# A change to a kernel

A Trainium2 kernel in raw Bass. Each change is traced through the code before it is run; then its result is given, and at the end why.

## The inputs

From the reference program:

~~~python
kernel_name = 'mk_seq_postln_d2_jaxref_r8_1966e7'
~~~

The reference program's inputs, by name, type and shape:

~~~text
L0_attn_x: float32 [16, 256, 128]
L0_attn_wq: float32 [128, 128]
L0_attn_wk: float32 [128, 128]
L0_attn_wv: float32 [128, 128]
L0_attn_wo: float32 [128, 128]
L0_ffn_Wfc_s: float32 [128, 512]
L0_ffn_bfc_s: float32 [512]
L0_ffn_Wproj_s: float32 [512, 128]
L0_ffn_bproj_s: float32 [128]
L0_ffn_Wr: float32 [128, 8]
L0_ffn_Wfc: float32 [8, 128, 512]
L0_ffn_bfc: float32 [8, 512]
L0_ffn_Wproj: float32 [8, 512, 128]
L0_ffn_bproj: float32 [8, 128]
L1_attn_Wq: float32 [128, 1024]
L1_attn_bq: float32 [1024]
L1_attn_Wk: float32 [128, 1024]
L1_attn_bk: float32 [1024]
L1_attn_Wv: float32 [128, 1024]
L1_attn_bv: float32 [1024]
L1_attn_Wo: float32 [1024, 128]
L1_attn_bo: float32 [128]
L1_ffn_ln_gamma: float32 [128]
L1_ffn_ln_beta: float32 [128]
L1_ffn_fc1_q: int32 [128, 512]
L1_ffn_fc1_scales: float32 [1, 512]
L1_ffn_fc1_bias: float32 [512]
L1_ffn_fc2_q: int32 [512, 128]
L1_ffn_fc2_scales: float32 [4, 128]
L1_ffn_fc2_bias: float32 [128]
~~~

## The kernel

This version passes the check below. Parts that the changes do not touch are left out, as marked.

~~~python
from contextlib import ExitStack
import numpy as np
import concourse.bass as bass
from concourse import mybir
F32 = mybir.dt.float32
BF16 = mybir.dt.bfloat16
F32R = mybir.dt.float32r
I32 = mybir.dt.int32
ALU = mybir.AluOpType
ACT = mybir.ActivationFunctionType
AX = mybir.AxisListType
P = 128
D = 128
B, S = 16, 256
N = B * S
NT = N // P
TPB = S // P
H0, DK0 = 16, 8
NS = 3
SLOTS = 6
KST = SLOTS * DK0
VW = 32
NE, HID = 8, 512
EXP = NE + 1
HC = HID // P
H1, DH1 = 16, 64
BLK = 512
NBLK = N // BLK
TBK = BLK // P
EPS = 1e-5
BIG = -1e30
UNITS = 12
GRP = 4
HG = 4
GATE_STEPS = 24
class Batch:
    def __init__(self, quad, rem, of=4, total=B):
        self.quad, self.rem, self.of, self.total = quad, rem, of, total
    def plus(self, k):
        r = self.rem + k
        return Batch(self.quad + r // self.of, r % self.of, self.of, self.total)
    def count(self, per, k=0):
        return self.quad * (self.of * per) + (self.rem * per + k)
    def fixed(self):
        return isinstance(self.quad, int)
    def index(self):
        return self.of * self.quad + self.rem if self.fixed() else None
    def valid(self):
        return not self.fixed() or 0 <= self.index() < self.total
def over_blocks(eng, step):
    step(0)
    with eng.Fori(1, NBLK) as n:
        step(n)
    step(NBLK)
def has(n):
    return not isinstance(n, int) or 0 <= n < NBLK
def wait(eng, sem, value):
    if not isinstance(value, int) or value > 0:
        eng.wait_ge(sem, value)
def over_sequences(eng, first, step):
    for b in range(first, 2):
        step(Batch(b // 4, b % 4))
    loops = (B - 4) // 4
    with eng.Fori(0, loops) as i:
        for r in range(4):
            step(Batch(i, 2 + r).plus(0))
    for b in range(2 + 4 * loops, B + 1):
        step(Batch(b // 4, b % 4))
def over_pairs(eng, step):
    for n in range(-2, 2):
        step(Batch(n // 2, n % 2, 2, NBLK))
    loops = (NBLK - 4) // 2
    with eng.Fori(0, loops) as i:
        for k in range(2, 4):
            step(Batch(i, 0, 2, NBLK).plus(k))
    for n in range(2 + 2 * loops, NBLK + 1):
        step(Batch(n // 2, n % 2, 2, NBLK))
def expert(k):
    return (k + 1) % EXP
def build(nc, t):
    ctx = ExitStack()
    with ctx:
        def sb(name, shape, dt=F32):
            return ctx.enter_context(nc.sbuf_tensor(name, shape, dt))
        def sem(name):
            return ctx.enter_context(nc.semaphore(name))
        bank = [ctx.enter_context(nc.psum_tensor(f"bank{i}", [P, 512], F32)) for i in range(8)]
        X = sb("X", [P, NT, D])
        XT = sb("XT", [P, N])
# ... lines 90 to 98 left out
        a0 = sb("a0", [P, 6, D])
        rope = sb("rope", [P, 2, S])
        identf = sb("identf", [P, P])
        identb = sb("identb", [P, P], BF16)
        maskb = sb("maskb", [P, P], BF16)
        oneh = sb("oneh", [P, H0, P], BF16)
        dtab = sb("dtab", [P, S])
        rank = sb("rank", [P, NE])
        wr = sb("wr", [P, NE])
        arenaA = sb("arenaA", [P, 8192])
        arenaB = sb("arenaB", [P, 6144])
        ET = sb("ET", [P, UNITS, 512])
        arenaC = sb("arenaC", [P, 2 * TPB * H1 * DH1])
        Vc = arenaC[:, :].rearrange("p (r t h d) -> p r t h d", r=2, t=TPB, h=H1)
        def carve(arena):
            at = [0]
            def piece(words, dt=F32):
                at[0] += words
                ap = arena[:, at[0] - words:at[0]]
                return ap if dt is F32 else ap.bitcast(dt)
            return piece
        pieceC, pieceB = carve(arenaC), carve(arenaB)
        piece2 = carve(arenaA)
        gate = piece2(NT * 32).rearrange("p (n e) -> p n e", e=32)
        gateT = piece2(NBLK * P).rearrange("p (n t) -> p n t", t=P)
        probs, ge, wt, sel1, sel2, prb2 = (piece2(NT * NE).rearrange("p (n e) -> p n e", e=NE) for _ in range(6))
        gmax, gsum, grec, top1, top2, wmax, wmax2, tsum, trec = (piece2(NT) for _ in range(9))
        hid = arenaB[:, :].rearrange("p (r c t) -> p r c t", r=3, c=HC)
        gb = piece2(TBK * EXP).rearrange("p (n e) -> p n e", e=EXP)
        gTb = piece2(P)
        b2 = piece2(TBK * D).rearrange("p (i d) -> p i d", d=D)
        QK = arenaA[:, :].rearrange("p (r k c t) -> p r k c t", r=2, k=2, c=8)
        pieceB3 = carve(arenaB)
        attT = pieceB3(8 * S).rearrange("p (c t) -> p c t", c=8)
        num = pieceB3(8 * S).rearrange("p (c t) -> p c t", c=8)
        den3, rec3 = pieceB3(S), pieceB3(S)
        PRODUCTS = ((0, 0), (0, 1), (1, 0))
        spread = pieceB3(8 * P).rearrange("p (c n) -> p c n", c=8)
        def unit3(j):
            half, k = divmod(j, 6)
            u = k // 2
            return half, k % 2, u, range(4 * half, 4 * half + 4) if u == 2 else range(4 * half + 2 * u, 4 * half + 2 * u + 2)
        def weights3(pair, odd, k):
            half, q = divmod(pair, 4)
            if k == 0:
                return ET[:, 6 * half + 2 * (q // 2) + odd, (q % 2) * S:(q % 2 + 1) * S]
            return ET[:, 6 * half + 4 + odd, q * P:(q + 1) * P]
        den_step = sem("den_step")
        spread_ready = sem("spread_ready")
        ones3 = sb("ones3", [P, HG, 32])
        pieceB4 = carve(arenaB)
        hT = pieceB4(2 * BLK).rearrange("p (r t) -> p r t", r=2)
        yT = pieceB4(2 * HC * BLK).rearrange("p (r c t) -> p r c t", r=2, c=HC)
        xn2 = pieceB4(BLK).rearrange("p (t d) -> p t d", d=D)
        f1 = sb("f1", [P, HID])
        f2 = sb("f2", [P, HC, D])
# ... lines 155 to 161 left out
        fd = pieceC4(2 * HID).rearrange("p (a n) -> p a n", a=2)
        pieceD4 = carve(arenaC)
        base4 = pieceD4(2 * BLK).rearrange("p (r t d) -> p r t d", r=2, d=D)
        yo = pieceD4(BLK).rearrange("p (t d) -> p t d", d=D)
        half_bias = pieceD4(D)
        bst4 = sb("bst4", [P, TBK, 6])
        mv4 = sb("mv4", [P, TBK, 2])
        veps4 = sb("veps4", [P, TBK])
        rstd4 = sb("rstd4", [P, TBK])
        stack = arenaA[:, :].bitcast(BF16).rearrange("p (r k h t) -> p r k h t", r=4, k=2, h=8)
        xb = pieceC(2 * S).rearrange("p (r t) -> p r t", r=2)
        ropet = pieceC(4 * S).rearrange("p (k a t) -> p k a t", k=2, a=2)
        qk = pieceC(2 * S).rearrange("p (k t) -> p k t", k=2)
        rem1 = pieceC(2 * S).rearrange("p (k t) -> p k t", k=2)
        parts = pieceC(NS * S, BF16).rearrange("p (s k t) -> p s k t", s=NS, k=2)
        V0 = pieceB(4 * TPB * H0 * VW).rearrange("p (r t h d) -> p r t h d", r=4, t=TPB, h=H0)
        av0 = pieceB(2 * 512).rearrange("p (a n) -> p a n", a=2)
        nm = sb("nm", [P, TPB, H0])
        nmr = sb("nmr", [P, TPB, H0])
# ... lines 181 to 185 left out
        yres = sb("yres", [P, TBK, D])
        bst = sb("bst", [P, TBK, 6])
        mv = sb("mv", [P, TBK, 2])
        veps = sb("veps", [P, TBK])
        rstd = sb("rstd", [P, TBK])
        mhalf = sb("mhalf", [P, TBK])
        epsc = sb("epsc", [P, TBK])
        beat = sb("beat", [P, UNITS + 1])
        xn = sb("xn", [P, TBK, D])
        with ExitStack() as stage2:
            w1 = stage2.enter_context(nc.sbuf_tensor("w1", [P, EXP, HID], F32))
            w2 = stage2.enter_context(nc.sbuf_tensor("w2", [P, EXP, HC, D], F32))
        wide = H1 * DH1
        wqkv0 = sb("wqkv0", [P, 3, wide], F32R)
        spread_r = sb("spread_r", [P, 8, P], F32R)
        wqkv = [wqkv0, sb("wqkv1", [P, 3, wide], F32R)]
        xt3 = sb("xt3", [P, 2, 2, S], F32R)
        recs = sb("recs", [P, 2, S], F32R)
        scr = nc.dram_tensor("scr", (2, 2, NS, DK0, H0, S), BF16).ap()
        a0_in = sem("a0_in")
        rope_in = sem("rope_in")
        w_in = sem("w_in")
        wr_in = sem("wr_in")
        x_in = sem("x_in")
        xb_in = [sem("xb_in0"), sem("xb_in1")]
        w1_in = sem("w1_in")
        w3_in = sem("w3_in")
        w4_in = sem("w4_in")
# ... lines 214 to 222 left out
        max_ready = sem("max_ready")
# ... lines 224 to 227 left out
        sc_ready = sem("sc_ready")
        exp_done = sem("exp_done")
        sel_done = sem("sel_done")
        av_ready = sem("av_ready")
# ... lines 232 to 243 left out
        xT_copied = sem("xT_copied")
# ... lines 245 to 252 left out
        up_ready = sem("up_ready")
        gelu_done = sem("gelu_done")
        down_ready = sem("down_ready")
        acc_done = sem("acc_done")
        ln2_step = sem("ln2_step")
        rstd2_step = sem("rstd2_step")
        xn2_done = sem("xn2_done")
        xn2_kept = sem("xn2_kept")
        xT2_ready = sem("xT2_ready")
        xT2_copied = sem("xT2_copied")
        xt3_done = sem("xt3_done")
        w_coarse = sem("w_coarse")
        w_fine = sem("w_fine")
        ones_step = sem("ones_step")
        p3_ready = sem("p3_ready")
        relu_done = sem("relu_done")
        v3_done = sem("v3_done")
        s3_ready = sem("s3_ready")
        s3_taken = sem("s3_taken")
        num_ready = sem("num_ready")
        num_copied = sem("num_copied")
        att3_done = sem("att3_done")
# ... lines 275 to 279 left out
        deq_step = sem("deq_step")
# ... lines 281 to 295 left out
        def _(sp):
            def load_block(b):
                if not b.valid():
                    return
                wait(sp, proj_done, b.plus(-2).count(3, 3) if not b.fixed() or b.index() >= 2 else 0)
                at = b.count(S)
                src = t["xT"][:, at:at + S] if b.fixed() else t["xT"][:, bass.ds(at, S)]
                sp.dma_start(xb[:, b.rem % 2, :], src).then_inc(xb_in[b.rem % 2], 16)
# ... lines 304 to 353 left out
            def store(n):
                if has(n):
                    sp.wait_ge(xo_done, n + 1)
                    out = t["out"].rearrange("(n p) d -> p n d", p=P)
                    out = out[:, n * TBK:(n + 1) * TBK, :] if isinstance(n, int) else out[:, bass.ds(n * TBK, TBK), :]
                    sp.dma_start(out, xn[:, :, :]).then_inc(out_done, 16)
# ... lines 360 to 362 left out
        def _(pe):
            def head_rows(h):
                lo = 64 * (h // 8)
                return slice(lo, lo + KST), h % 8
# ... lines 367 to 451 left out
            def transpose_max(b):
                pe.wait_ge(nm_step, b.count(5, 5))
                wait(pe, ln_step, b.count(5, -9))
                if b.fixed():
                    wait(pe, v_copied, min(b.index() + 2, B))
                ps = bank[6][:, 0:S // 2].bitcast(BF16)
                for i in range(TPB):
                    last = nc.tensor.transpose(ps[:, i * P:(i + 1) * P],
                                               nmp[:, i].rearrange("p a s h -> p (a s h)"), identb[:, :])
                last.then_inc(nmt_ready, 1)
            def transpose_att(b):
                pe.wait_ge(att_done, b.count(2, 2))
                for i in range(TPB):
                    last = nc.tensor.transpose(bank[7][:, i * P:(i + 1) * P], att0[:, i, :], identf[:, :])
                last.then_inc(attT_ready, 1)
            def out_project(b):
                pe.wait_ge(attT_copied, b.count(1, 1))
                for i in range(TPB):
                    last = nc.tensor.matmul(bank[6][:, i * D:(i + 1) * D], attT0[:, i * P:(i + 1) * P], a0[:, 5, :],
                                            start=True, stop=True)
                last.then_inc(wo_ready, 1)
            def transpose_norm(b):
                pe.wait_ge(xn_done, b.count(1, 1))
                for i in range(TPB):
                    last = nc.tensor.transpose(bank[7][:, i * P:(i + 1) * P], xn[:, i, :], identf[:, :])
                last.then_inc(xT_ready, 1)
            def route(first, end):
                for i in range(first, end):
                    last = nc.tensor.matmul(bank[2][:, i * NE:(i + 1) * NE], XT[:, i * P:(i + 1) * P], wr[:, :],
                                            start=True, stop=True)
                return last
# ... lines 483 to 485 left out
                def scores(n):
                    for _ in range(n):
                        if now.valid():
                            score_unit(now, done["s"])
                        done["s"] += 1
                def maxima(n):
                    for _ in range(n):
                        if nxt.valid():
                            max_unit(nxt, done["m"])
                        done["m"] += 1
# ... lines 496 to 540 left out
            over_sequences(pe, -2, step)
            pe.wait_ge(xT_copied, B)
            pe.wait_ge(exp_done, B * UNITS)
            pe.wait_ge(max_taken, B * UNITS)
            pe.wait_ge(av_copied, 2 * B)
            pe.wait_ge(ln_step, 5 * B)
            route(NT - TPB, NT).then_inc(route_ready, 1)
            pe.wait_ge(w1_in, (2 + 2 * EXP) * 16)
            pe.wait_ge(gate_step, 4)
            def transpose_gates(half):
                if half == 0:
                    pe.wait_ge(gate_step, GATE_STEPS)
                wait(pe, gateT_copied, half)
                for i in range(4):
                    n = 4 * half + i
                    last = nc.tensor.transpose(bank[7][:, i * P:(i + 1) * P], gate[:, n * TBK:(n + 1) * TBK, :]
                                               .rearrange("p n e -> p (n e)"), identf[:, :])
                last.then_inc(gateT_ready, 1)
            def up(n, e):
                x = XT[:, n * BLK:(n + 1) * BLK] if isinstance(n, int) else XT[:, bass.ds(n * BLK, BLK)]
                for c in range(HC):
                    wait(pe, gelu_done, n * (EXP * HC) + (e * HC + c - 3))
                    nc.tensor.matmul(bank[c][:, :], w1[:, expert(e), c * P:(c + 1) * P], x, start=True, stop=True).then_inc(up_ready, 1)
            def down(n, e):
                pe.wait_ge(gelu_done, n * (EXP * HC) + (e * HC + HC))
                wait(pe, acc_done, n * EXP + (e - 2))
                ps = bank[4 + e % 3]
                if e == EXP - 1:
                    pe.wait_ge(gTb_done, n + 1)
                for i in range(TBK):
                    out = ps[:, i * D:(i + 1) * D]
                    if e == EXP - 1:
                        nc.tensor.matmul(out, gTb[:, :], b2[:, i, :], start=True, stop=False, skip_group_check=True)
                    for c in range(HC):
                        last = nc.tensor.matmul(out, hid[:, e % 3, c, i * P:(i + 1) * P], w2[:, expert(e), c, :],
                                                start=(e < EXP - 1 and c == 0), stop=(c == HC - 1), skip_group_check=True)
                last.then_inc(down_ready, 1)
            def transpose_block(n):
                pe.wait_ge(xn2_done, n + 1)
                wait(pe, xT2_copied, n)
                for i in range(TBK):
                    last = nc.tensor.transpose(bank[7][:, i * P:(i + 1) * P], xn[:, i, :], identf[:, :])
                last.then_inc(xT2_ready, 1)
            def moe(n):
                if has(n):
                    up(n, 0)
                for e in range(1, EXP):
                    if has(n):
                        up(n, e)
                    if isinstance(n, int) and n == 0 and e in (3, 4):
                        transpose_gates(e - 3)
                    if e == 3 and has(n - 1):
                        transpose_block(n - 1)
                    if has(n):
                        down(n, e - 1)
                if has(n):
                    down(n, EXP - 1)
            over_blocks(pe, moe)
            pe.wait_ge(xT2_copied, NBLK)
            pe.wait_ge(acc_done, NBLK * EXP)
            pe.wait_ge(w3_in, 14 * 16)
            pe.wait_ge(w_coarse, 4)
# ... lines 603 to 659 left out
            def spread3(b, v):
                if v == 0:
                    pe.wait_ge(den_step, b.count(7, 7))
                    wait(pe, ln3_step, b.count(6, -5))
                wait(pe, att3_done, b.count(HG, v - 1))
                for i in range(2):
                    for part in range(2):
                        last = nc.tensor.matmul(bank[6 + v % 2][:, i * S:(i + 1) * S],
                                                spread_r[:, 2 * v + i, :], recs[:, part, :],
                                                start=(part == 0), stop=(part == 1))
                last.then_inc(spread_ready, 1)
            def out_project3(b):
                pe.wait_ge(att3_done, b.count(HG, HG))
                for i in range(TPB):
                    for c in range(8):
                        last = nc.tensor.matmul(bank[6][:, i * D:(i + 1) * D], attT[:, c, i * P:(i + 1) * P],
                                                wo[:, c, :], start=(c == 0), stop=(c == 7), skip_group_check=True)
                last.then_inc(o3_ready, 1)
# ... lines 678 to 695 left out
            def transpose4(n):
                pe.wait_ge(h_done, n.count(1, 1))
                wait(pe, hT_copied, n.count(1))
                for i in range(TBK):
                    last = nc.tensor.transpose(bank[7][:, i * P:(i + 1) * P], xn2[:, i, :], identf[:, :])
                last.then_inc(hT_ready, 1)
            def up4(n):
                pe.wait_ge(hT_copied, n.count(1, 1))
                for c in range(HC):
                    wait(pe, silu_done, n.count(HC, c - 3))
                    nc.tensor.matmul(bank[c][:, :], f1[:, c * P:(c + 1) * P], hT[:, n.rem, :],
                                     start=True, stop=True).then_inc(up4_ready, 1)
            def down4(n, half):
                if half == 0:
                    pe.wait_ge(silu_done, n.count(HC, HC))
                    wait(pe, z_step, n.count(9, -8))
                for i in (2 * half, 2 * half + 1):
                    for c in range(HC):
                        last = nc.tensor.matmul(bank[4 + n.rem][:, i * D:(i + 1) * D],
                                                yT[:, n.rem, c, i * P:(i + 1) * P], f2[:, c, :],
                                                start=(c == 0), stop=(c == HC - 1))
                if half == 1:
                    last.then_inc(down4_ready, 1)
            def ffn(n):
                nxt, prev = n.plus(1), n.plus(-1)
                if n.valid():
                    up4(n)
                if prev.valid():
                    down4(prev, 0)
                if nxt.valid():
                    transpose4(nxt)
                if prev.valid():
                    down4(prev, 1)
            over_pairs(pe, ffn)
        @block.vector
        def _(dve):
# ... lines 732 to 740 left out
            def pass_on():
                nc.vector.tensor_copy(beat[:, UNITS:UNITS + 1], mhalf[:, 0:1])
            def rotate(b):
                for k in range(2):
                    dve.wait_ge(proj_done, b.count(3, k + 1))
                    nc.vector.tensor_tensor(ropet[:, k], bank[6 + k][:, :].rearrange("p (a t) -> p a t", a=2),
                                            rope[:, :, :], op=ALU.mult).then_inc(rope_read, 1)
                dve.wait_ge(rope_read, b.count(2, 2))
                wait(dve, part_step, b.count(3, 0))
                nc.vector.tensor_tensor(qk[:, :, :], ropet[:, :, 0, :], ropet[:, :, 1, :], op=ALU.add).then_inc(rope_step, 1)
                dve.wait_ge(rope_step, b.count(1, 1))
                wait(dve, scr_out, b.count(96, 0))
                nc.vector.tensor_copy(parts[:, 0], qk[:, :, :]).then_inc(part1, 1)
            def take_max(b, j):
                g, u = divmod(j, 3)
                dve.wait_ge(max_ready, b.count(UNITS, j + 1))
                if j == 0:
                    wait(dve, nm_step, b.count(5, 0))
                if u == 0:
                    out, keys = nm[:, 0, 4 * g:4 * g + 4], P
                else:
                    out, keys = nm[:, 1, 4 * g + 2 * u - 2:4 * g + 2 * u], S
                nc.vector.tensor_reduce(out, bank[2 + j % 2][:, :].rearrange("p (h k) -> p h k", k=keys),
                                        axis=AX.X, op=ALU.max, negate=True).then_inc(max_taken, 1)
# ... lines 765 to 777 left out
            def normalise(b, a):
                dve.wait_ge(avT_ready, b.count(2, a + 1))
                av = bank[7 - a][:, :].rearrange("p (n d) -> p n d", d=VW)
                nc.vector.reciprocal(rden[:, a], av[:, :, DK0:DK0 + 1]).then_inc(rden_done, 1)
                dve.wait_ge(rden_done, b.count(2, a + 1))
                if a == 0:
                    wait(dve, attT_ready, b.count(1, 0))
                half = att0[:, :, a * D // 2:(a + 1) * D // 2].rearrange("p t (h d) -> p t h d", d=DK0)
                nc.vector.tensor_tensor(half, av[:, :, 0:DK0].rearrange("p (t h) d -> p t h d", t=TPB),
                                        rden[:, a].rearrange("p (t h) d -> p t h d", t=TPB)
                                        .to_broadcast([P, TPB, H0 // 2, DK0]), op=ALU.mult).then_inc(att_done, 1)
# ... lines 789 to 803 left out
            def apply_norm(b):
                dve.wait_ge(rstd_step, b.count(2, 2))
                wait(dve, xT_ready, b.count(1, 0))
                wait(dve, xn_kept, b.count(1, 0))
                for i in range(TPB):
                    last = nc.vector.tensor_scalar(xn[:, i, :], yres[:, i, :], mv[:, i, 0:1], rstd[:, i:i + 1],
                                                   ALU.subtract, ALU.mult)
                last.then_inc(xn_done, 1)
# ... lines 812 to 829 left out
            def gated(ins):
                steps[0] += 1
                ins.then_inc(gate_step, 1)
                dve.wait_ge(gate_step, steps[0])
            def every(ap):
                return ap.rearrange("p (n o) -> p n o", o=1).to_broadcast([P, NT, NE])
# ... lines 836 to 861 left out
            def block_of(n):
                return X[:, n * TBK:(n + 1) * TBK, :] if isinstance(n, int) else X[:, bass.ds(n * TBK, TBK), :]
# ... lines 864 to 885 left out
            def moe(n):
                if not has(n):
                    return
                wait(dve, acc_done, n * EXP)
                g = gate[:, n * TBK:(n + 1) * TBK, 0:EXP] if isinstance(n, int) else gate[:, bass.ds(n * TBK, TBK), 0:EXP]
                nc.vector.tensor_copy(gb[:, :, :], g).then_inc(gb_done, 1)
                dve.wait_ge(gb_done, n + 1)
                for e in range(EXP):
                    accumulate(n, e)
                dve.wait_ge(acc_done, n * EXP + EXP)
                for i in range(TBK):
                    nc.vector.bn_stats(bst[:, i, :], yres[:, i, :]).then_inc(ln2_step, 1)
                dve.wait_ge(ln2_step, n * 8 + 4)
                pass_on()
                for i in range(TBK):
                    nc.vector.bn_aggr(mv[:, i, :], bst[:, i, :]).then_inc(ln2_step, 1)
                dve.wait_ge(rstd2_step, n * 2 + 2)
                wait(dve, xT2_ready, n)
                wait(dve, xn2_kept, n)
                for i in range(TBK):
                    last = nc.vector.tensor_scalar(xn[:, i, :], yres[:, i, :], mv[:, i, 0:1], rstd[:, i:i + 1],
                                                   ALU.subtract, ALU.mult)
                last.then_inc(xn2_done, 1)
            dve.wait_ge(xn_kept, B)
            over_blocks(dve, moe)
            dve.wait_ge(w3_in, 14 * 16)
            dve.wait_ge(deq_step, 4)
            dve.wait_ge(xn2_kept, NBLK)
            dve.wait_ge(down_ready, NBLK * EXP)
            for k, w in enumerate((wq, wk, wv)):
                dve.wait_ge(w_coarse, k + 1)
                nc.vector.tensor_tensor(wqkv[1][:, k, :], w[:, :], wqkv[0][:, k, :].bitcast(F32),
                                        op=ALU.subtract).then_inc(w_fine, 1)
            def add_bias3(b, u):
                dve.wait_ge(p3_ready, b.count(UNITS, u + 9))
                if u == 0:
                    wait(dve, num_ready, b.count(8, -8))
                i, half = divmod(u, 2)
                out = Vc[:, b.rem % 2, i, half * 8:(half + 1) * 8, :].rearrange("p h d -> p (h d)")
                nc.vector.tensor_tensor(out, bank[u % 2][:, :], bv[:, half * 512:(half + 1) * 512],
                                        op=ALU.add).then_inc(v3_done, 1)
            def weight3(b, j):
                dve.wait_ge(s3_ready, b.count(UNITS, j + 1))
                half, odd, u, pairs = unit3(j)
                if j % 6 == 0:
                    wait(dve, num_ready, b.count(8, 4 * half - 4))
                if u == 2:
                    shape, tab = [P, 4, P], dtab[:, 0:P]
                else:
                    shape, tab = [P, 2, S], dtab[:, :]
                nc.vector.tensor_tensor(ET[:, j, :].rearrange("p (h q) -> p h q", h=shape[1]),
                                        bank[2 + j % 2][:, :].rearrange("p (h q) -> p h q", h=shape[1]),
                                        tab[:, None, :].to_broadcast(shape), op=ALU.mult).then_inc(s3_taken, 1)
            def divide3(b, g):
                dve.wait_ge(num_copied, b.count(HG, g + 1))
                dve.wait_ge(spread_ready, b.count(HG, g + 1))
                if g == 0:
                    wait(dve, o3_ready, b.count(1, 0))
                nc.vector.tensor_tensor(attT[:, 2 * g:2 * g + 2, :].rearrange("p c t -> p (c t)"),
                                        num[:, 2 * g:2 * g + 2, :].rearrange("p c t -> p (c t)"), bank[6 + g % 2][:, :],
                                        op=ALU.mult).then_inc(att3_done, 1)
            def invert3(b, half):
# ... lines 948 to 954 left out
                dve.wait_ge(den_step, b.count(7, 3 * half + 2))
                nc.vector.tensor_copy(recs[:, 0, q], rec3[:, q]).then_inc(den_step, 1)
                dve.wait_ge(den_step, b.count(7, 3 * half + 3))
                nc.vector.tensor_tensor(recs[:, 1, q], rec3[:, q], recs[:, 0, q].bitcast(F32),
                                        op=ALU.subtract).then_inc(den_step, 1)
            def residual3(b):
                dve.wait_ge(o3_ready, b.count(1, 1))
# ... lines 962 to 964 left out
                nc.vector.tensor_tensor(yres[:, 0:TPB, :], bank[6][:, 0:TPB * D].rearrange("p (t d) -> p t d", d=D),
                                        x, op=ALU.add).then_inc(ln3_step, 1)
                dve.wait_ge(ln3_step, b.count(6, 1))
                nc.vector.tensor_tensor(yres[:, 0:TPB, :], yres[:, 0:TPB, :],
                                        bo[:, None, :].to_broadcast([P, TPB, D]), op=ALU.add).then_inc(ln3_step, 1)
                dve.wait_ge(ln3_step, b.count(6, 2))
                for i in range(TPB):
# ... lines 972 to 976 left out
            def apply3(b):
                dve.wait_ge(rstd3_step, b.count(2, 2))
                at = b.count(TPB)
                for i in range(TPB):
                    x = X[:, at + i, :] if b.fixed() else X[:, bass.ds(at + i, 1), :].rearrange("p o d -> p (o d)")
                    last = nc.vector.tensor_scalar(x, yres[:, i, :], mv[:, i, 0:1], rstd[:, i:i + 1],
                                                   ALU.subtract, ALU.mult)
                last.then_inc(xn3_done, 1)
# ... lines 985 to 1004 left out
            def tile4(n, i):
                at = n.count(TBK, i)
                return X[:, at, :] if n.fixed() else X[:, bass.ds(at, 1), :].rearrange("p o d -> p (o d)")
            def moments(n):
                wait(dve, h_done, n.count(1))
                for i in range(TBK):
                    nc.vector.bn_stats(bst4[:, i, :], tile4(n, i)).then_inc(pre_step, 1)
                dve.wait_ge(pre_step, n.count(8, 4))
                pass_on()
                for i in range(TBK):
                    nc.vector.bn_aggr(mv4[:, i, :], bst4[:, i, :]).then_inc(pre_step, 1)
            def apply_pre(n):
                dve.wait_ge(prstd_step, n.count(2, 2))
                wait(dve, hT_ready, n.count(1))
                for i in range(TBK):
                    last = nc.vector.tensor_scalar(xn2[:, i, :], tile4(n, i), mv4[:, i, 0:1], rstd4[:, i:i + 1],
                                                   ALU.subtract, ALU.mult)
                last.then_inc(h_done, 1)
# ... lines 1023 to 1035 left out
            def apply_last(n):
                dve.wait_ge(rstd4_step, n.count(2, 2))
                wait(dve, out_done, n.count(16))
                for i in range(TBK):
                    last = nc.vector.tensor_scalar(xn[:, i, :], yo[:, i, :], mv[:, i, 0:1], rstd[:, i:i + 1],
                                                   ALU.subtract, ALU.mult)
                last.then_inc(xo_done, 1)
            def ffn(n):
                nxt2, prev = n.plus(2), n.plus(-1)
                if prev.valid():
                    residual4(prev)
                if nxt2.valid():
                    moments(nxt2)
                if prev.valid():
                    apply_last(prev)
                if nxt2.valid():
                    apply_pre(nxt2)
            over_pairs(dve, ffn)
        @block.scalar
        def _(act):
            def load_later(b):
                part = {-1: 0, 0: 1, 1: 2, 14: 3, 15: 4}.get(b.index() if b.fixed() else None)
                if part is None:
                    return
                if part == 0:
                    act.dma_start(b1[:, :, :], t["b1"]).then_inc(w1_in, 16)
                for e in range(2 * part, min(2 * part + 2, EXP)):
                    act.dma_start(w1[:, e, :], t["w1s"] if e == 0 else t["w1"][e - 1]).then_inc(w1_in, 16)
                    act.dma_start(w2[:, e], (t["w2s"] if e == 0 else t["w2"][e - 1])
                                  .rearrange("(c p) n -> p c n", p=P)).then_inc(w1_in, 16)
            def exponentials(b, j):
                act.wait_ge(sc_ready, b.count(UNITS, j + 1))
                if j % 3 == 0:
                    wait(act, av_ready, b.count(4, j // 3 - 3))
                nc.scalar.activation(ET[:, j, :], bank[j % 2][:, :], ACT.Exp, scale=DK0 ** -0.5).then_inc(exp_done, 1)
            def copy_values(b):
                act.wait_ge(proj_done, b.count(3, 3))
                wait(act, av_ready, b.count(4, -12))
                nc.scalar.activation(V0[:, b.rem, :, :, 0:DK0],
                                     bank[6][:, 0:TPB * D].rearrange("p (t h d) -> p t h d", t=TPB, d=DK0),
                                     ACT.Copy).then_inc(v_copied, 1)
            def copy_av(b, a):
                act.wait_ge(av_ready, b.count(4, 2 * a + 2))
                wait(act, avT_ready, b.count(2, a - 1))
                nc.scalar.activation(av0[:, a], bank[4 + a][:, :], ACT.Copy).then_inc(av_copied, 1)
            def second_part(b):
                act.wait_ge(part_step, b.count(3, 1))
                nc.scalar.activation(parts[:, 1], rem1[:, :, :], ACT.Copy).then_inc(part_step, 1)
            def copy_att(b):
                act.wait_ge(attT_ready, b.count(1, 1))
                wait(act, wo_ready, b.count(1, 0))
                nc.scalar.activation(attT0[:, :], bank[7][:, 0:S], ACT.Copy).then_inc(attT_copied, 1)
            def copy_tokens(b):
                act.wait_ge(xT_ready, b.count(1, 1))
                at = b.count(S)
                x = XT[:, at:at + S] if b.fixed() else XT[:, bass.ds(at, S)]
                nc.scalar.activation(x, bank[7][:, 0:S], ACT.Copy).then_inc(xT_copied, 1)
            def copy_max(b):
                act.wait_ge(nmt_ready, b.count(1, 1))
                nc.scalar.activation(nmt[:, :], bank[6][:, 0:S // 2].bitcast(BF16), ACT.Copy).then_inc(nmt_copied, 1)
            def step(b):
                nxt, nxt2, prev = b.plus(1), b.plus(2), b.plus(-1)
# ... lines 1098 to 1108 left out
                    if j == 1 and prev.valid():
                        copy_av(prev, 1)
                    if j == 9 and b.valid():
                        copy_av(b, 0)
                if nxt.valid():
                    copy_max(nxt)
                load_later(b)
            act.wait_ge(consts, 1)
            over_sequences(act, -2, step)
            act.wait_ge(gate_step, 4)
            nc.scalar.activation(prb2, probs, ACT.Exp).then_inc(gate_exp, 1)
            def moe(n):
                for e in range(EXP):
                    if has(n):
                        for c in range(HC):
                            act.wait_ge(up_ready, n * (EXP * HC) + (e * HC + c + 1))
                            if c == 0:
                                wait(act, down_ready, n * EXP + (e - 2))
                            nc.scalar.activation(hid[:, e % 3, c, :], bank[c][:, :], ACT.Gelu_apprx_tanh,
                                                 bias=b1[:, expert(e), c:c + 1]).then_inc(gelu_done, 1)
                    if isinstance(n, int) and n == 0 and e in (3, 4):
                        half = e - 3
                        act.wait_ge(gateT_ready, half + 1)
                        nc.scalar.activation(gateT[:, 4 * half:4 * half + 4, :].rearrange("p n t -> p (n t)"),
                                             bank[7][:, :], ACT.Copy).then_inc(gateT_copied, 1)
                    if e == 3 and has(n - 1):
                        act.wait_ge(xT2_ready, n)
                        m = n - 1
                        x = XT[:, m * BLK:(m + 1) * BLK] if isinstance(m, int) else XT[:, bass.ds(m * BLK, BLK)]
                        nc.scalar.activation(x, bank[7][:, :], ACT.Copy).then_inc(xT2_copied, 1)
            over_blocks(act, moe)
            act.wait_ge(w3_in, 14 * 16)
            act.wait_ge(up_ready, NBLK * EXP * HC)
            for k, w in enumerate((wq, wk, wv)):
                nc.scalar.activation(wqkv[0][:, k, :], w[:, :], ACT.Copy).then_inc(w_coarse, 1)
            act.wait_ge(down_ready, NBLK * EXP)
            nc.scalar.activation(spread_r[:, :, :], spread, ACT.Copy).then_inc(w_coarse, 1)
            def cosformer(b):
                nxt, prev = b.plus(1), b.plus(-1)
                def copy_num(b, g):
                    act.wait_ge(num_ready, b.count(8, 2 * g + 2))
                    wait(act, att3_done, b.count(HG, g - 3))
                    nc.scalar.activation(num[:, 2 * g:2 * g + 2, :].rearrange("p c t -> p (c t)"), bank[4][:, :], ACT.Copy).then_inc(num_copied, 1)
                for j in range(UNITS):
                    if j < 8 and nxt.valid():
                        act.wait_ge(p3_ready, nxt.count(UNITS, j + 1))
                        if j == 0:
                            wait(act, s3_ready, nxt.count(UNITS, -UNITS))
# ... lines 1157 to 1180 left out
        def _(pool):
            zero = pool.to_reg(0.0)
            def split(b):
                pool.wait_ge(part1, b.count(1, 1))
                nc.gpsimd.tensor_tensor(rem1[:, :, :], qk[:, :, :], parts[:, 0], op=ALU.subtract).then_inc(part_step, 1)
                pool.wait_ge(part_step, b.count(3, 2))
                nc.gpsimd.tensor_tensor(parts[:, 2], rem1[:, :, :], parts[:, 1], op=ALU.subtract).then_inc(part_step, 1)
            def select(b, j):
                pool.wait_ge(exp_done, b.count(UNITS, j + 1))
                nc.gpsimd.tensor_tensor(beat[:, j:j + 1], mhalf[:, 0:1], mhalf[:, 0:1], op=ALU.add)
                if j % 3 == 2:
                    e, n = ET[:, j, :].rearrange("p (h q) -> p h q", q=P), 4
                else:
                    e, n = ET[:, j, :].rearrange("p (h q) -> p h q", q=S)[:, :, 0:P], 2
                nc.gpsimd.affine_select(out=e, in_=e, compare_op=ALU.is_ge, fill=zero, base=0,
                                        pattern=[[0, n], [1, P]], channel_multiplier=-1).then_inc(sel_done, 1)
            def deviation(b):
                pool.wait_ge(ln_step, b.count(5, 5))
                nc.gpsimd.tensor_tensor(veps[:, 0:TPB], mv[:, 0:TPB, 1], epsc[:, 0:TPB], op=ALU.add).then_inc(rstd_step, 1)
                pool.wait_ge(rstd_step, b.count(2, 1))
                nc.gpsimd.tensor_tensor(rstd[:, 0:TPB], veps[:, 0:TPB], mhalf[:, 0:TPB], op=ALU.pow).then_inc(rstd_step, 1)
            def keep(b):
                pool.wait_ge(xn_done, b.count(1, 1))
                at = b.count(TPB)
                x = X[:, at:at + TPB, :] if b.fixed() else X[:, bass.ds(at, TPB), :]
                nc.gpsimd.tensor_copy(x, xn[:, 0:TPB, :]).then_inc(xn_kept, 1)
            def step(b):
                nxt2, prev = b.plus(2), b.plus(-1)
                for j in range(UNITS):
                    if b.valid():
                        select(b, j)
                    if j == 3 and nxt2.valid():
                        split(nxt2)
                    if j == 7 and prev.valid():
                        deviation(prev)
                    if j == 10 and prev.valid():
                        keep(prev)
            pool.wait_ge(consts, 1)
            over_sequences(pool, -2, step)
            pool.wait_ge(fq_in, 64)
            for a in range(2):
                nc.gpsimd.tensor_scalar(fd[:, a], fq[:, a], -128.0, None, ALU.add).then_inc(deq_step, 1)
                pool.wait_ge(deq_step, 2 * a + 1)
                w = f1[:, :] if a == 0 else f2[:, :, :].rearrange("p c n -> p (c n)")
                nc.gpsimd.tensor_tensor(w, fd[:, a], fs[:, a], op=ALU.mult).then_inc(deq_step, 1)
            def deviations(ready, at, step_sem, tiles, base, mv=mv, veps=veps, rstd=rstd):
                pool.wait_ge(ready, at)
                nc.gpsimd.tensor_tensor(veps[:, 0:tiles], mv[:, 0:tiles, 1], epsc[:, 0:tiles], op=ALU.add).then_inc(step_sem, 1)
                pool.wait_ge(step_sem, base + 1)
                nc.gpsimd.tensor_tensor(rstd[:, 0:tiles], veps[:, 0:tiles], mhalf[:, 0:tiles], op=ALU.pow).then_inc(step_sem, 1)
            def moe(n):
                if has(n):
                    wait(pool, down_ready, n * EXP)
                    if isinstance(n, int) and n == 0:
                        pool.wait_ge(gateT_copied, 2)
                    g = gateT[:, n, :] if isinstance(n, int) else gateT[:, bass.ds(n, 1), :].rearrange("p o t -> p (o t)")
                    nc.gpsimd.tensor_copy(gTb[:, :], g).then_inc(gTb_done, 1)
                    deviations(ln2_step, n * 8 + 8, rstd2_step, TBK, n * 2)
                    pool.wait_ge(xn2_done, n + 1)
                    x = X[:, n * TBK:(n + 1) * TBK, :] if isinstance(n, int) else X[:, bass.ds(n * TBK, TBK), :]
                    nc.gpsimd.tensor_copy(x, xn[:, :, :]).then_inc(xn2_kept, 1)
            over_blocks(pool, moe)
            pool.wait_ge(xT2_copied, NBLK)
            pool.wait_ge(down_ready, NBLK * EXP)
            def cosformer(b):
                nxt2, prev = b.plus(2), b.plus(-1)
                if nxt2.valid():
                    wait(pool, p3_ready, nxt2.count(UNITS, -UNITS))
                    at = nxt2.count(S)
                    x = XT[:, at:at + S] if nxt2.fixed() else XT[:, bass.ds(at, S)]
                    hi, lo = xt3[:, nxt2.rem % 2, 0, :], xt3[:, nxt2.rem % 2, 1, :]
                    nc.gpsimd.tensor_copy(hi, x).then_inc(xt3_done, 1)
                    pool.wait_ge(xt3_done, nxt2.count(2, 1))
                    nc.gpsimd.tensor_tensor(beat[:, 0:1], mhalf[:, 0:1], mhalf[:, 0:1], op=ALU.add)
                    nc.gpsimd.tensor_tensor(lo, x, hi.bitcast(F32), op=ALU.subtract).then_inc(xt3_done, 1)
                if prev.valid():
                    deviations(ln3_step, prev.count(6, 6), rstd3_step, TPB, prev.count(2, 0))
            over_sequences(pool, -2, cosformer)
            pool.wait_ge(xn3_done, B)
            pool.wait_ge(num_ready, 8 * B)
            nc.gpsimd.tensor_tensor(half_bias[:, :], fb2[:, :], mhalf[:, 0:1].to_broadcast([P, D]), op=ALU.mult).then_inc(bias_step, 1)
            def twice(n):
                at = n.count(TBK)
                x = X[:, at:at + TBK, :] if n.fixed() else X[:, bass.ds(at, TBK), :]
                wait(pool, z_step, n.count(9, -8))
                nc.gpsimd.tensor_tensor(base4[:, n.rem], x, x, op=ALU.add).then_inc(base_step, 1)
                pool.wait_ge(base_step, n.count(2, 1))
                nc.gpsimd.tensor_tensor(base4[:, n.rem], base4[:, n.rem], half_bias[:, None, :].to_broadcast([P, TBK, D]),
                                        op=ALU.subtract).then_inc(base_step, 1)
            def ffn(n):
                nxt2, prev = n.plus(2), n.plus(-1)
                if prev.valid():
                    deviations(z_step, prev.count(9, 9), rstd4_step, TBK, prev.count(2))
                if nxt2.valid():
                    deviations(pre_step, nxt2.count(8, 8), prstd_step, TBK, nxt2.count(2), mv4, veps4, rstd4)
                if n.valid():
                    if n.fixed() and n.index() == 0:
                        pool.wait_ge(bias_step, 1)
                    twice(n)
            over_pairs(pool, ffn)
def constants():
    bf16 = mybir.dt.np(BF16)
    half = DK0 // 2
# ... lines 1284 to 1288 left out
    at = np.arange(P)
# ... lines 1290 to 1307 left out
    b2 = np.zeros((TBK, 32, TBK, D), np.float32)
    for k in range(TBK):
        b2[k, 0, k] = i["L0_ffn_bproj_s"]
# ... lines 1311 to 1322 left out
def kernel(**inputs):
# ... lines 1324 to 1328 left out
    t = {k: nc.dram_tensor(f"in_{k}", v.shape, mybir.dt.from_np(v.dtype), kind="ExternalInput").ap()
         for k, v in given.items()}
    t["out"] = nc.dram_tensor("out", (N, D), F32, kind="ExternalOutput").ap()
# ... lines 1332 to 1335 left out
~~~

## The check

Each version is built for the chip and then run in the instruction-level simulator with its race detector on. The run must end, and the outputs must be finite and agree with the reference within bounds. A version can fail by a data race, a semaphore race, a deadlock, NaN or inf, wrong values, a read of memory that it has not written, or a refusal by the build. The simulator fills memory that was never written with NaN and refuses most reads of bytes that still belong to an earlier tile.

## Change 1, to the kernel above

~~~diff
--- before.py
+++ after.py
@@ -33,6 +33,7 @@
 GRP = 4
 HG = 4
 GATE_STEPS = 24
+ARENA2 = -(-(NT * 32 + NBLK * P + 6 * NT * NE + 9 * NT + TBK * EXP + P + TBK * D) // 64) * 64
 class Batch:
     def __init__(self, quad, rem, of=4, total=B):
         self.quad, self.rem, self.of, self.total = quad, rem, of, total
@@ -105,10 +106,32 @@
         dtab = sb("dtab", [P, S])
         rank = sb("rank", [P, NE])
         wr = sb("wr", [P, NE])
-        arenaA = sb("arenaA", [P, 8192])
         arenaB = sb("arenaB", [P, 6144])
-        ET = sb("ET", [P, UNITS, 512])
         arenaC = sb("arenaC", [P, 2 * TPB * H1 * DH1])
+        with ExitStack() as stage1:
+            def sb1(name, shape, dt=F32):
+                return stage1.enter_context(nc.sbuf_tensor(name, shape, dt))
+            arenaA = sb1("arenaA", [P, 8192])
+            ET = sb1("ET", [P, UNITS, 512])
+            w1 = sb1("w1", [P, EXP, HID])
+        with ExitStack() as stage2:
+            def sb2(name, shape, dt=F32):
+                return stage2.enter_context(nc.sbuf_tensor(name, shape, dt))
+            arena2 = sb2("arena2", [P, ARENA2])
+            xp = sb2("xp", [P, 2, BLK], F32R)
+            w1_coarse = sb2("w1_coarse", [P, EXP, HID], F32R)
+            sb2("unused", [P, 8192 + UNITS * 512 - ARENA2 - 2 * BLK - EXP * HID])
+            w1_fine = sb2("w1_fine", [P, EXP, HID], F32R)
+            w2 = sb2("w2", [P, EXP, HC, D])
+        w1p = (w1_coarse, w1_fine)
+        arenaA3 = sb("arenaA3", [P, 8192])
+        ET3 = sb("ET3", [P, UNITS, 512])
+        wide = H1 * DH1
+        wqkv0 = sb("wqkv0", [P, 3, wide], F32R)
+        spread_r = sb("spread_r", [P, 8, P], F32R)
+        wqkv = [wqkv0, sb("wqkv1", [P, 3, wide], F32R)]
+        xt3 = sb("xt3", [P, 2, 2, S], F32R)
+        recs = sb("recs", [P, 2, S], F32R)
         Vc = arenaC[:, :].rearrange("p (r t h d) -> p r t h d", r=2, t=TPB, h=H1)
         def carve(arena):
             at = [0]
@@ -118,7 +141,7 @@
                 return ap if dt is F32 else ap.bitcast(dt)
             return piece
         pieceC, pieceB = carve(arenaC), carve(arenaB)
-        piece2 = carve(arenaA)
+        piece2 = carve(arena2)
         gate = piece2(NT * 32).rearrange("p (n e) -> p n e", e=32)
         gateT = piece2(NBLK * P).rearrange("p (n t) -> p n t", t=P)
         probs, ge, wt, sel1, sel2, prb2 = (piece2(NT * NE).rearrange("p (n e) -> p n e", e=NE) for _ in range(6))
@@ -127,7 +150,7 @@
         gb = piece2(TBK * EXP).rearrange("p (n e) -> p n e", e=EXP)
         gTb = piece2(P)
         b2 = piece2(TBK * D).rearrange("p (i d) -> p i d", d=D)
-        QK = arenaA[:, :].rearrange("p (r k c t) -> p r k c t", r=2, k=2, c=8)
+        QK = arenaA3[:, :].rearrange("p (r k c t) -> p r k c t", r=2, k=2, c=8)
         pieceB3 = carve(arenaB)
         attT = pieceB3(8 * S).rearrange("p (c t) -> p c t", c=8)
         num = pieceB3(8 * S).rearrange("p (c t) -> p c t", c=8)
@@ -141,8 +164,8 @@
         def weights3(pair, odd, k):
             half, q = divmod(pair, 4)
             if k == 0:
-                return ET[:, 6 * half + 2 * (q // 2) + odd, (q % 2) * S:(q % 2 + 1) * S]
-            return ET[:, 6 * half + 4 + odd, q * P:(q + 1) * P]
+                return ET3[:, 6 * half + 2 * (q // 2) + odd, (q % 2) * S:(q % 2 + 1) * S]
+            return ET3[:, 6 * half + 4 + odd, q * P:(q + 1) * P]
         den_step = sem("den_step")
         spread_ready = sem("spread_ready")
         ones3 = sb("ones3", [P, HG, 32])
@@ -192,15 +215,6 @@
         epsc = sb("epsc", [P, TBK])
         beat = sb("beat", [P, UNITS + 1])
         xn = sb("xn", [P, TBK, D])
-        with ExitStack() as stage2:
-            w1 = stage2.enter_context(nc.sbuf_tensor("w1", [P, EXP, HID], F32))
-            w2 = stage2.enter_context(nc.sbuf_tensor("w2", [P, EXP, HC, D], F32))
-        wide = H1 * DH1
-        wqkv0 = sb("wqkv0", [P, 3, wide], F32R)
-        spread_r = sb("spread_r", [P, 8, P], F32R)
-        wqkv = [wqkv0, sb("wqkv1", [P, 3, wide], F32R)]
-        xt3 = sb("xt3", [P, 2, 2, S], F32R)
-        recs = sb("recs", [P, 2, S], F32R)
         scr = nc.dram_tensor("scr", (2, 2, NS, DK0, H0, S), BF16).ap()
         a0_in = sem("a0_in")
         rope_in = sem("rope_in")
@@ -262,6 +276,8 @@
         xT2_copied = sem("xT2_copied")
         xt3_done = sem("xt3_done")
         w_coarse = sem("w_coarse")
+        w1_split = sem("w1_split")
+        xp_done = sem("xp_done")
         w_fine = sem("w_fine")
         ones_step = sem("ones_step")
         p3_ready = sem("p3_ready")
@@ -557,10 +573,16 @@
                                                .rearrange("p n e -> p (n e)"), identf[:, :])
                 last.then_inc(gateT_ready, 1)
             def up(n, e):
-                x = XT[:, n * BLK:(n + 1) * BLK] if isinstance(n, int) else XT[:, bass.ds(n * BLK, BLK)]
+                if e == 0:
+                    pe.wait_ge(xp_done, 2 * n + 2)
+                if isinstance(n, int) and n == 0:
+                    pe.wait_ge(w1_split, EXP + e + 1)
                 for c in range(HC):
                     wait(pe, gelu_done, n * (EXP * HC) + (e * HC + c - 3))
-                    nc.tensor.matmul(bank[c][:, :], w1[:, expert(e), c * P:(c + 1) * P], x, start=True, stop=True).then_inc(up_ready, 1)
+                    for k, (v, u) in enumerate(PRODUCTS):
+                        last = nc.tensor.matmul(bank[c][:, :], w1p[v][:, expert(e), c * P:(c + 1) * P], xp[:, u, :],
+                                                start=(k == 0), stop=(k == 2))
+                    last.then_inc(up_ready, 1)
             def down(n, e):
                 pe.wait_ge(gelu_done, n * (EXP * HC) + (e * HC + HC))
                 wait(pe, acc_done, n * EXP + (e - 2))
@@ -933,7 +955,7 @@
                     shape, tab = [P, 4, P], dtab[:, 0:P]
                 else:
                     shape, tab = [P, 2, S], dtab[:, :]
-                nc.vector.tensor_tensor(ET[:, j, :].rearrange("p (h q) -> p h q", h=shape[1]),
+                nc.vector.tensor_tensor(ET3[:, j, :].rearrange("p (h q) -> p h q", h=shape[1]),
                                         bank[2 + j % 2][:, :].rearrange("p (h q) -> p h q", h=shape[1]),
                                         tab[:, None, :].to_broadcast(shape), op=ALU.mult).then_inc(s3_taken, 1)
             def divide3(b, g):
@@ -1115,6 +1137,12 @@
                 load_later(b)
             act.wait_ge(consts, 1)
             over_sequences(act, -2, step)
+            act.wait_ge(max_ready, UNITS * B)
+            act.wait_ge(av_ready, 4 * B)
+            act.wait_ge(w1_in, (2 + 2 * EXP) * 16)
+            for k in range(EXP):
+                e = expert(k)
+                nc.scalar.activation(w1_coarse[:, e, :], w1[:, e, :], ACT.Copy).then_inc(w1_split, 1)
             act.wait_ge(gate_step, 4)
             nc.scalar.activation(prb2, probs, ACT.Exp).then_inc(gate_exp, 1)
             def moe(n):
@@ -1217,6 +1245,23 @@
                         keep(prev)
             pool.wait_ge(consts, 1)
             over_sequences(pool, -2, step)
+            def split_block(n):
+                wait(pool, up_ready, n * (EXP * HC))
+                nc.gpsimd.tensor_tensor(beat[:, 0:1], mhalf[:, 0:1], mhalf[:, 0:1], op=ALU.add)
+                x = XT[:, n * BLK:(n + 1) * BLK] if isinstance(n, int) else XT[:, bass.ds(n * BLK, BLK)]
+                nc.gpsimd.tensor_copy(xp[:, 0, :], x).then_inc(xp_done, 1)
+                pool.wait_ge(xp_done, 2 * n + 1)
+                nc.gpsimd.tensor_tensor(beat[:, 1:2], mhalf[:, 0:1], mhalf[:, 0:1], op=ALU.add)
+                nc.gpsimd.tensor_tensor(xp[:, 1, :], x, xp[:, 0, :].bitcast(F32), op=ALU.subtract).then_inc(xp_done, 1)
+            pool.wait_ge(sc_ready, UNITS * B)
+            pool.wait_ge(max_ready, UNITS * B)
+            pool.wait_ge(xT_copied, B)
+            split_block(0)
+            for k in range(EXP):
+                e = expert(k)
+                pool.wait_ge(w1_split, EXP + k)
+                nc.gpsimd.tensor_tensor(w1_fine[:, e, :], w1[:, e, :], w1_coarse[:, e, :].bitcast(F32),
+                                        op=ALU.subtract).then_inc(w1_split, 1)
             pool.wait_ge(fq_in, 64)
             for a in range(2):
                 nc.gpsimd.tensor_scalar(fd[:, a], fq[:, a], -128.0, None, ALU.add).then_inc(deq_step, 1)
@@ -1229,16 +1274,20 @@
                 pool.wait_ge(step_sem, base + 1)
                 nc.gpsimd.tensor_tensor(rstd[:, 0:tiles], veps[:, 0:tiles], mhalf[:, 0:tiles], op=ALU.pow).then_inc(step_sem, 1)
             def moe(n):
+                if has(n) and not (isinstance(n, int) and n == 0):
+                    split_block(n)
+                if has(n - 1):
+                    deviations(ln2_step, n * 8, rstd2_step, TBK, n * 2 - 2)
+                    pool.wait_ge(xn2_done, n)
+                    at = (n - 1) * TBK
+                    x = X[:, at:at + TBK, :] if isinstance(n, int) else X[:, bass.ds(at, TBK), :]
+                    nc.gpsimd.tensor_copy(x, xn[:, :, :]).then_inc(xn2_kept, 1)
                 if has(n):
                     wait(pool, down_ready, n * EXP)
                     if isinstance(n, int) and n == 0:
                         pool.wait_ge(gateT_copied, 2)
                     g = gateT[:, n, :] if isinstance(n, int) else gateT[:, bass.ds(n, 1), :].rearrange("p o t -> p (o t)")
                     nc.gpsimd.tensor_copy(gTb[:, :], g).then_inc(gTb_done, 1)
-                    deviations(ln2_step, n * 8 + 8, rstd2_step, TBK, n * 2)
-                    pool.wait_ge(xn2_done, n + 1)
-                    x = X[:, n * TBK:(n + 1) * TBK, :] if isinstance(n, int) else X[:, bass.ds(n * TBK, TBK), :]
-                    nc.gpsimd.tensor_copy(x, xn[:, :, :]).then_inc(xn2_kept, 1)
             over_blocks(pool, moe)
             pool.wait_ge(xT2_copied, NBLK)
             pool.wait_ge(down_ready, NBLK * EXP)
~~~

### Trace

1. Hunks in diff order.
 - `ARENA2` is a new size.
 - `arenaA`, `ET` and `w1` move into `stage1`. `arena2`, `xp`, `w1_coarse`, `unused`, `w1_fine` and `w2` go into `stage2`. `arenaA3`, `ET3`, `wqkv0`, `spread_r`, `wqkv1`, `xt3` and `recs` follow after both stages close.
 - `piece2` carves `arena2`. `QK` uses `arenaA3`. `weights3` and `weight3` use `ET3`.
 - The old tail block of `w1`/`w2`/`wqkv0`…`recs` is removed.
 - Semaphores `w1_split` and `xp_done` are added.
 - `up` runs three products per bank c (0 to 3).
 - ACT writes `w1_coarse`.
 - Pool gains `split_block` and writes `w1_fine`. Pool's `moe` is reordered.

2. Sizes, in fp32 words per partition. `ARENA2` = 1024 + 1024 + 1728 + 288 + 36 + 128 + 512 = 4740, rounded up to 4800. Offsets from the start of the shared region:
 - `stage1`: `arenaA` 0–8192, `ET` 8192–14336, `w1` 14336–18944.
 - `stage2`: `arena2` 0–4800, `xp` 4800–5824, `w1_coarse` 5824–10432, `unused` (3904 words) 10432–14336, `w1_fine` 14336–18944, `w2` 18944–23552.
 - After both: `arenaA3` 0–8192, `ET3` 8192–14336, `wqkv0` to 17408, `spread_r` to 18432, `wqkv1` to 21504, `xt3` to 22528, `recs` to 23040.

 The reuse on leaving a `with` block is what the kernel relies on, both before and after. Without it, about 65,000 words would be needed, against roughly 53,000 words (208 KiB) in all.

3. Does `w1_fine` land exactly on `w1`? Both are 14336–18944 with the same shape. The Pool subtract reads `w1[:, e, :]` and writes the same elements in place. ACT's reads of `w1` are finished, because Pool's first wait is `w1_split` ≥ 9, which is all nine ACT increments. That use is sound.

4. `w1_split` values: ACT brings it to 9. Pool waits 9 + k and increments to 10 + k. PE waits `EXP + e + 1`, so 10 for e=0 and 18 for e=8. Both engines walk `expert(k)` in the same order, so the counts line up and no wait can be met by a foreign increment.

5. Does `w1_coarse` hit live `ET` or `stack`? It covers part of `stack` r=2, all of r=3, and `ET` units 0–4. ACT waits `max_ready` 192 and `av_ready` 64, and its own exponentials already waited `sc_ready` to 192. Those are the completions of the PE readers. `xp` (inside `stack` r=2) is covered by Pool's `sc_ready` and `max_ready` waits. Closed by these lines.

6. `xp` across blocks: for n=0 Pool takes `xp_done` to 2 and PE waits 2. For n=4 Pool waits `up_ready` 144, so all readers of block 3 are complete, then raises `xp_done` to 9 and 10; PE waits 10. For n=7 the wait is 252 and the values are 15 and 16. Tokens `XT[n]` are overwritten only after `xT2_ready`, which PE issues after `up(n, 0)` waited `xp_done`. Nothing is lost there.

7. Could the Pool reorder hang? In `moe(n)`, Pool splits block n once `up(n-1, 8)` is done, then does the deviation of n-1 at `ln2_step` 8n, then the gate copy after `down_ready` 9n. PE's `down(n-1, 8)` needs `gTb_done` n, supplied by Pool's previous trip before that split. `transpose_block(n-1)` needs `xn2_done` n, which needs `rstd2_step` 2n, supplied in Pool's same trip after the split. `moe(8)` finishes block 7 and skips the rest. No cycle appears in the printed lines.

8. Operands: an `F32R` output from an ACT copy and from a Pool copy or subtract already exists for `wqkv0` and `xt3`. The three products add into one bank with `start` only on k=0. The Trainium skill's PSUM page states that the first matmul of a group clears the written bits of the bank and that later ones accumulate, which is the use here.

9. What is allocated after `recs`? Previously the block ending in `recs` stood last among the `sb` calls, so `w2`'s 512-word excess over `recs` met nothing. Now `recs` ends at 23040 while `w2` runs to 23552. The next `sb` calls in program order are `ones3 = sb("ones3", [P, HG, 32])`, 128 words, and `f1 = sb("f1", [P, HID])`, 512 words. `ones3` takes 23040–23168 and `f1` takes 23168–23680. The strip 23040–23552 is exactly `w2[:, 8]`, expert 8 in full (18944 + 8·512 = 23040). `f1` therefore shares 384 words with it.

10. Is `f1` written while `w2[:, 8]` is live? Pool, before its `moe`, runs `nc.gpsimd.tensor_tensor(w, fd[:, a], fs[:, a], op=ALU.mult)` with `w = f1[:, :]` for a=0, after `fq_in` and `deq_step`. Expert 8 is used at k=7, in `down(n, 7)` for every n from 0 to 7. So Pool's write falls inside the lifetime of `w2[:, 8]`. The load itself is ordered earlier through `w1_in` and `w1_split`.

11. Does anything order `down(0, 7)` against that write? `down(0, 7)` waits `gelu_done` 32 and `acc_done` 5. PE has by then waited `xp_done` 2 and `w1_split` 18, both raised by Pool before the dequantisation. `gTb_done`, which follows the dequantisation on Pool, is waited only in `down(0, 8)`, later on PE. The gate transposes wait DVE and ACT counts; DVE's `deq_step` wait comes after `over_blocks`. The body of `accumulate` is left out, but no printed line forms an order. PE reading `w2[:, 8]` and Pool writing `f1` are thus two accesses to the same SBUF bytes with nothing between them. As the Trainium skill's overview puts it, the engines run in parallel and only semaphores order them.

12. Consequences past the race: on a chip, blocks 1 to 7 would read dequantised `f1` words as expert 8's down weights, giving wrong values. `ones3` shares the other 128 words of that strip; its writer is left out, so nothing is claimed about it.

13. Weighing: the in-place split, the counts and the Pool reorder hold. The fault is in the layout: tensors now follow the shorter third overlay, and `f1` lands on the end of `w2`. The unordered Pool write against PE's read should be reported as a data race.

Verdict before the run: it fails with a data race (chance of passing: 7 in 100).

### Result

The version failed with a data race.

~~~text
RaceCondition: Single-core race (core 0)
READ(w2) without proper synchronization with prior op WRITE(f1) which is Pool instruction #484, but this READ is only synchronized with Pool instructions through #482.
Prior Instruction I-9950 :  PL TensorTensor wait:S[deq_step]>=1 out=[dt.float32@f1_set:[[512, 128], [1, 512]]] in=[dt.float32@arenaC_set+2048:[[4096, 128], [1, 512]], dt.float32@arenaC_set+1024:[[4096, 128], [1, 512]]] op=AluOpType.mult  update:S[deq_step]++1
Current Instruction I-2570 :  PE Matmult out=[dt.float32@bank5_set:[[512, 128], [1, 128]]] in=[dt.float32@w2_set+4224:[[4608, 128], [1, 128]], dt.float32@arenaB_set+2560:[[6144, 128], [1, 128]]] start_tensor_calc=False stop_tensor_calc=False tile_size=(128, 128) tile_position=(0, 0) 
~~~

## Trying a fix

Steps 9 to 11 already found this fault. The message's Pool #484 is the dequantising multiply that writes `f1`. PE's read at w2_set+4224 lies in expert 8, whose 512 words start at w2 offset 4096, and it is ordered with Pool only through #482.

~~~diff
--- before.py
+++ after.py
@@ -133,4 +133,5 @@
         xt3 = sb("xt3", [P, 2, 2, S], F32R)
         recs = sb("recs", [P, 2, S], F32R)
+        sb("tail", [P, 2 * EXP * HID - 6 * wide - 8 * P - 6 * S])
         Vc = arenaC[:, :].rearrange("p (r t h d) -> p r t h d", r=2, t=TPB, h=H1)
         def carve(arena):
~~~

The new tensor has 9216 - 6144 - 1024 - 1536 = 512 words, so it ends at 23552, where `w2` ends. Both `ones3` and `f1` then start beyond every overlay. The peak equals that of the original layout, which also needed 23552 words besides the fixed tensors, so space should suffice. No wait or count changes. The remaining risk is a second fault in the new splitting that the early race hid. Chance of passing: 86 in 100.

The patched version passed the check.

The run confirms the layout repair in the simulator; the patched version was not run on a chip. The patch cures the fault: `w2[:, 8]` shares no bytes with `f1` or `ones3` any longer, and no wait was added. It gives up no part of the change and costs 512 words per partition of padding, which the original peak already held. The pad's formula restates the tensor sizes by hand, so a resized overlay needs it mended.

## Why change 1 failed

The deciding rule comes from the code's layout: the next allocation starts where the last overlay ends, not where the longest one ends. Before the change no printed `sb` call followed `recs`, so the 512-word excess of `stage2` over the tensors laid on it met no printed tensor.

A chip would be harmed (not run): from block 1 on, PE has waited on `gTb_done` and so reads `f1` data as weights.

The trace in hindsight. The forecast was right, for the right cause; steps 9 to 11 decided it. Two steps hold wrong numbers that do not touch the verdict. In step 2, `6 * NT * NE` is 1536, not 1728, so `ARENA2` is 4548 rounded up to 4608; `xp` is then 4608–5632, `w1_coarse` 5632–10240 and `unused` 4096 words. `unused` absorbs the difference, so `w1_fine` and `w2` stand where step 2 put them. In step 5, `w1_coarse` therefore reaches `ET` units 0–3, not 0–4. The race also settles step 11's doubt about `accumulate`, left out: it gives no order. Step 12's wrong values were not seen in a run, since the race ended it; the shared bytes of `ones3` follow from the printed sizes, but its writer is left out. The patched version, which keeps the split, the counts and the Pool reorder, supports steps 3 to 8, apart from step 5's unit count, in the simulator only.

To carry over. When overlaid SBUF scopes move ahead of other allocations, compare the end of each overlay with the point where the next tensor starts. If the last overlay is not the longest, list every access to the tensors placed in the longer one's tail, and every access to that tail through the overlay. Each such pair with a write needs an order, and neither side may overwrite a value that the other still needs.
